# Coefficient broadcast loads and the last output store moved across segment boundaries in the attention-plus-MoE megakernel

A Trainium2 kernel in raw Bass, reviewed for correctness before it was run.

## The reference

~~~python
import numpy as np
import jax
import jax.numpy as jnp
def _softmax(x, axis=-1):
    return jax.nn.softmax(x, axis=axis)
def _gelu(x):
    return jax.nn.gelu(x, approximate=True)
def _silu(x):
    return jax.nn.silu(x)
def _sigmoid(x):
    return jax.nn.sigmoid(x)
def _layernorm(x, axis=-1, eps=1e-05):
    m = jnp.mean(x, axis=axis, keepdims=True)
    v = jnp.var(x, axis=axis, keepdims=True)
    return (x - m) / jnp.sqrt(v + eps)
def _scatter_add(tgt, idx, src, axis=0):
    return tgt.at[idx].add(src)
def _segment_sum(src, seg, n):
    return jax.ops.segment_sum(src, seg, n)
kernel_name = 'mk_seq_postln_d1_jaxref_r8_61ddaf'
def setup_inputs(seed: int=0):
    np.random.seed(seed)
    _w = jnp.asarray
    def _L0_attn_setup():
        import jax, jax.numpy as jnp
        import numpy as np
        key = jax.random.key(seed)
        ks = jax.random.split(key, 5)
        B, S, D = (2, 256, 128)
        scale = 0.02
        return {'x': jax.random.normal(ks[0], (B, S, D), dtype=jnp.float32), 'q_proj_weight': jax.random.normal(ks[1], (D, D), dtype=jnp.float32) * scale, 'k_proj_weight': jax.random.normal(ks[2], (D, D), dtype=jnp.float32) * scale, 'v_proj_weight': jax.random.normal(ks[3], (D, D), dtype=jnp.float32) * scale, 'o_proj_weight': jax.random.normal(ks[4], (D, D), dtype=jnp.float32) * scale}
    _L0_attn_in = _L0_attn_setup()
    def _L0_ffn_setup():
        import jax, jax.numpy as jnp
        import numpy as np
        H = 128
        I = 64
        E = 64
        G = 8
        TOPK_GROUP = 4
        K = 8
        I_SH = 128
        SCALE = 2.5
        def _route(x, router_w, e_bias):
            T = x.shape[0]
            scores = jax.nn.sigmoid(x.astype(jnp.float32) @ router_w.T.astype(jnp.float32))
            sfc = jax.lax.stop_gradient(scores) + e_bias[None, :]
            group_scores = jax.lax.top_k(sfc.reshape(T, G, E // G), 2)[0].sum(-1)
            _, gidx = jax.lax.top_k(group_scores, TOPK_GROUP)
            gmask = jax.nn.one_hot(gidx, G, dtype=sfc.dtype).sum(1)
            smask = jnp.repeat(gmask, E // G, axis=1)
            masked = jnp.where(smask > 0, sfc, 0.0)
            _, topk_idx = jax.lax.top_k(masked, K)
            w = jnp.take_along_axis(scores, topk_idx, axis=1)
            w = w / (w.sum(-1, keepdims=True) + 1e-20)
            return (topk_idx, w * SCALE)
        key = jax.random.key(seed)
        ks = jax.random.split(key, 9)
        s = 0.02
        return {'hidden_states': jax.random.normal(ks[0], (2, 128, H), jnp.float32), 'router_w': jax.random.normal(ks[1], (E, H), jnp.float32) * s, 'e_bias': jnp.zeros((E,), jnp.float32), 'Wg': jax.random.normal(ks[2], (E, H, I), jnp.float32) * s, 'Wu': jax.random.normal(ks[3], (E, H, I), jnp.float32) * s, 'Wd': jax.random.normal(ks[4], (E, I, H), jnp.float32) * s, 'SWg': jax.random.normal(ks[5], (H, I_SH), jnp.float32) * s, 'SWu': jax.random.normal(ks[6], (H, I_SH), jnp.float32) * s, 'SWd': jax.random.normal(ks[7], (I_SH, H), jnp.float32) * s}
    _L0_ffn_in = _L0_ffn_setup()
    _d = {'L0_attn_x': _L0_attn_in['x'], 'L0_attn_q_proj_weight': _L0_attn_in['q_proj_weight'], 'L0_attn_k_proj_weight': _L0_attn_in['k_proj_weight'], 'L0_attn_v_proj_weight': _L0_attn_in['v_proj_weight'], 'L0_attn_o_proj_weight': _L0_attn_in['o_proj_weight'], 'L0_ffn_router_w': _L0_ffn_in['router_w'], 'L0_ffn_e_bias': _L0_ffn_in['e_bias'], 'L0_ffn_Wg': _L0_ffn_in['Wg'], 'L0_ffn_Wu': _L0_ffn_in['Wu'], 'L0_ffn_Wd': _L0_ffn_in['Wd'], 'L0_ffn_SWg': _L0_ffn_in['SWg'], 'L0_ffn_SWu': _L0_ffn_in['SWu'], 'L0_ffn_SWd': _L0_ffn_in['SWd']}
    _x0 = _d['L0_attn_x']
    _d['L0_attn_x'] = jax.random.normal(jax.random.fold_in(jax.random.key(seed), 1), (8, 512, 128), dtype=_x0.dtype)
    del _x0
    return _d
def reference(L0_attn_x, L0_attn_q_proj_weight, L0_attn_k_proj_weight, L0_attn_v_proj_weight, L0_attn_o_proj_weight, L0_ffn_router_w, L0_ffn_e_bias, L0_ffn_Wg, L0_ffn_Wu, L0_ffn_Wd, L0_ffn_SWg, L0_ffn_SWu, L0_ffn_SWd):
    def _L0_attn_ref(x, q_proj_weight, k_proj_weight, v_proj_weight, o_proj_weight):
        import jax, jax.numpy as jnp
        import numpy as np
        num_heads = 16
        B, S, d_in = x.shape
        d_k = q_proj_weight.shape[0]
        head_size = d_k // num_heads
        def split_heads(t):
            return t.reshape(B, S, num_heads, head_size).transpose(0, 2, 1, 3)
        q = split_heads(jnp.einsum('bsd,kd->bsk', x, q_proj_weight))
        k = split_heads(jnp.einsum('bsd,kd->bsk', x, k_proj_weight))
        v = split_heads(jnp.einsum('bsd,kd->bsk', x, v_proj_weight))
        scale = jnp.float32(head_size) ** (-0.5)
        scores = jnp.einsum('bhtc,bhkc->bhtk', q, k) * scale
        causal = jnp.tril(jnp.ones((S, S), dtype=bool))
        scores = jnp.where(causal, scores, -jnp.inf)
        attn = jax.nn.softmax(scores, axis=-1)
        out = jnp.einsum('bhtk,bhkc->bhtc', attn, v)
        out = out.transpose(0, 2, 1, 3).reshape(B, S, d_k)
        return jnp.einsum('bsv,dv->bsd', out, o_proj_weight)
    def _L0_ffn_ref(hidden_states, router_w, e_bias, Wg, Wu, Wd, SWg, SWu, SWd):
        import jax, jax.numpy as jnp
        import numpy as np
        H = 128
        I = 64
        E = 64
        G = 8
        TOPK_GROUP = 4
        K = 8
        I_SH = 128
        SCALE = 2.5
        def _route(x, router_w, e_bias):
            T = x.shape[0]
            scores = jax.nn.sigmoid(x.astype(jnp.float32) @ router_w.T.astype(jnp.float32))
            sfc = jax.lax.stop_gradient(scores) + e_bias[None, :]
            group_scores = jax.lax.top_k(sfc.reshape(T, G, E // G), 2)[0].sum(-1)
            _, gidx = jax.lax.top_k(group_scores, TOPK_GROUP)
            gmask = jax.nn.one_hot(gidx, G, dtype=sfc.dtype).sum(1)
            smask = jnp.repeat(gmask, E // G, axis=1)
            masked = jnp.where(smask > 0, sfc, 0.0)
            _, topk_idx = jax.lax.top_k(masked, K)
            w = jnp.take_along_axis(scores, topk_idx, axis=1)
            w = w / (w.sum(-1, keepdims=True) + 1e-20)
            return (topk_idx, w * SCALE)
        orig_shape = hidden_states.shape
        x = hidden_states.reshape(-1, orig_shape[-1])
        T = x.shape[0]
        topk_idx, topk_w = _route(x, router_w, e_bias)
        coef = jnp.zeros((T, E), topk_w.dtype).at[jnp.arange(T)[:, None], topk_idx].add(topk_w)
        g = jnp.einsum('th,ehi->tei', x, Wg)
        u = jnp.einsum('th,ehi->tei', x, Wu)
        h = jax.nn.silu(g) * u * coef[:, :, None]
        moe_out = jnp.einsum('tei,eih->th', h, Wd)
        shared = jax.nn.silu(x @ SWg) * (x @ SWu) @ SWd
        return (moe_out + shared).reshape(orig_shape)
    x = L0_attn_x
    x = _layernorm(x + _L0_attn_ref(x, L0_attn_q_proj_weight, L0_attn_k_proj_weight, L0_attn_v_proj_weight, L0_attn_o_proj_weight), axis=-1)
    x = _layernorm(x + _L0_ffn_ref(x, L0_ffn_router_w, L0_ffn_e_bias, L0_ffn_Wg, L0_ffn_Wu, L0_ffn_Wd, L0_ffn_SWg, L0_ffn_SWu, L0_ffn_SWd), axis=-1)
    return x
_drawn_inputs = setup_inputs
def setup_inputs(seed=0):
    import zlib
    import numpy as np
    out = dict(_drawn_inputs(seed))
    spreads = {'L0_ffn_e_bias': (0.0, 0.8)}
    factors = {'L0_attn_q_proj_weight': 8.0,
     'L0_attn_k_proj_weight': 8.0,
     'L0_attn_v_proj_weight': 8.0,
     'L0_attn_o_proj_weight': 8.0,
     'L0_ffn_router_w': 8.0,
     'L0_ffn_Wg': 8.0,
     'L0_ffn_Wu': 8.0,
     'L0_ffn_Wd': 8.0,
     'L0_ffn_SWg': 8.0,
     'L0_ffn_SWu': 8.0,
     'L0_ffn_SWd': 8.0}
    for name, (base, spread) in spreads.items():
        noise = np.random.default_rng([zlib.crc32(name.encode()), seed]).standard_normal(out[name].shape)
        drawn = base * np.exp(spread * noise) if base else spread * noise
        out[name] = jnp.asarray(drawn.astype(out[name].dtype))
    for name, factor in factors.items():
        out[name] = (out[name] * factor).astype(out[name].dtype)
    return out
~~~

## The kernel before

This version passed the check below.

Parts that the change does not touch are left out, as marked.

~~~python
import math
from contextlib import ExitStack
import concourse.bass as bass
from concourse import mybir
F32 = mybir.dt.float32
F32R = mybir.dt.float32r
BF16 = mybir.dt.bfloat16
ALU = mybir.AluOpType
ACT = mybir.ActivationFunctionType
AX_X = mybir.AxisListType.X
P = 128
B, S, D = 8, 512, 128
NH, C = 16, 8
NT = S // P
E, I = 64, 64
PAIRS = E * I // P
SHARED = 0
UNITS = PAIRS + 1
NG = 8
GE = E // NG
TK_STEPS = 20
CONSTS = 5
TOPG, TOPK = 4, 8
ROUTE_SCALE = 2.5
EPS = 1e-5
HG = 4
GROUPS = NH // HG
SPLIT_BY_DVE = 3
CHUNKS = 5
PARTS = 3
QK_ROWS = PARTS * PARTS * C
STACK = 96
VW = C + 1
VPAD = NH * VW + 32 - VW
BIG = 3.0e38
FOUND = 1.0e38
HEAD_COLS = 1280
KB_AT = (0, 512, 1024, 896)
ST_PARTS = ((0,), (1, 3), (2,))
MX_PARTS = ((0, 1), (2,), (3,))
def attention_places(max_at, st_at, pace, proj_at, stack_at, tail_at, tk_pace):
    out = [(proj_at - 3.4, "ld", 0), (proj_at, "q", 0), (proj_at + 1, "k", 0), (proj_at + 2, "v", 0),
           (tail_at - 4, "ldtok", 0)]
    for step in range(2):
        out += [(proj_at + 0.5 + 0.4 * step, "qsplit", step),
                (proj_at + 1.5 + 0.4 * step, "ksplit", step)]
    for g in range(GROUPS):
        last = HG * (g + 1) * pace
        out += [(stack_at[g] + 0.02, "rs", g),
                (max_at + last + 0.42 * pace, "mT", g),
                (st_at + last + 0.1 * pace, "pv", g), (st_at + last + 0.42 * pace, "ot", g),
                (st_at + last + 0.54 * pace, "on", g)]
        for step in range(4):
            out.append((max_at + last + (0.12 * step - 0.12) * pace, "mn", 4 * g + step))
    for h in range(NH):
        for part, off in enumerate((0.05, 0.33, 0.55)):
            out.append((max_at + (h + off) * pace, "mx", 3 * h + part))
        for part, off in enumerate((0.2, 0.45, 0.7)):
            out.append((st_at + (h + off) * pace, "st", 3 * h + part))
        out.append((st_at + (h + 0.72) * pace, "mask", h))
    for after_tail, kind, i in ((0.1, "attT", 0), (1.1, "oproj", 0), (1.4, "ln", 0), (1.6, "ln", 1),
                                (1.8, "ln", 2), (2.15, "x1", 0), (2.8, "x1T", 0), (3.7, "router", 0)):
        out.append((tail_at + after_tail, kind, i))
    for step in range(TK_STEPS):
        out.append((tail_at + 4.1 + tk_pace * step, "tk", step))
    out.append((tail_at + 4.3 + tk_pace * TK_STEPS, "coefT", 0))
    return out
STEADY = attention_places(-54, -43, 2, -60, (-57, -56.8, -51.9, -43.9), -10, 0.23)
PACKED = {0: attention_places(5, 12, 1, 0, (2.1, 2.2, 2.3, 2.4), 29, 0.15),
          1: attention_places(23, 31, 1, 14, (19, 23, 24.1, 28.1), 60, 0.15)}
BEYOND = 2.5
def moe_places():
    out = []
    for u in range(UNITS):
        out += [(u, "g", u), (u + 0.25, "u", u), (u + 0.3, "a", u), (u + 0.55, "b", u),
                (u + 2.2, "d", u)]
        if u != SHARED:
            out.append((u + 0.6, "h", u))
    for j in range(PAIRS // 2):
        out.append((2 * j - 1.35 if j else -0.7, "c", j))
    out += [(UNITS + 1.25, "fin", 0), (UNITS + 1.7, "finT", 0), (UNITS + 1.8, "ln", 3),
            (UNITS + 2.1, "ln", 4), (UNITS + 2.4, "ln", 5), (UNITS + 2.8, "finx", 0)]
    return out
def order(first_step, last_step, batches):
    out = []
    for n in batches:
        for at, kind, i in STEADY:
            if first_step <= math.floor(n + (at - BEYOND) / UNITS) <= last_step:
                out.append((n * UNITS + at, kind, n, i))
        if first_step <= n <= last_step:
            out += [(n * UNITS + at, kind, n, i) for at, kind, i in moe_places()]
    return [(kind, n, i) for _, kind, n, i in sorted(out, key=lambda x: x[0])]
def prologue_order():
    here = set(order(-2, -1, range(B)))
    out = [(at, kind, n, i) for n in PACKED for at, kind, i in PACKED[n] if (kind, n, i) in here]
    assert len(out) == len(here)
    out += [(at, "wld", 0, j) for j, at in enumerate((-3, -2.9, 2.0, 2.41, 2.42))]
    out += [(at, "chunk", 0, j) for j, at in enumerate((2.21, 2.22, 2.23, 4, 5))]
    return [(kind, n, i) for _, kind, n, i in sorted(out, key=lambda x: x[0])]
BANK_SM = ("q", "k", "v", "mx", "mT")
BANK_O = ("pv", "ot", "attT", "oproj", "x1T", "router", "coefT", "finT")
LN = ("oproj", "finT")
class Segment:
    def __init__(self, tasks):
        self.tasks = tasks
        self.numbers = {}
        for kinds in (BANK_SM, BANK_O, LN, ("q", "k")) + tuple((k,) for k in {t[0] for t in tasks}):
            here = [t for t in tasks if t[0] in kinds]
            self.numbers[kinds] = {t: n + 1 for n, t in enumerate(here)}
    def nth(self, kinds, task):
        return self.numbers.get(kinds, {}).get(task, 0)
    def total(self, kinds):
        return len(self.numbers.get(kinds, {}))
def build(nc, x, xT, wqT, wkT, wvT, woT, rwT, bias, Wg, Wu, Wd, SWgu, SWd, ident, causal, out):
    x_tok = x.rearrange("(b t p) d -> b p t d", t=NT, p=P)
    out_tok = out.rearrange("(b t p) d -> b p t d", t=NT, p=P)
    q_rows_dram = nc.dram_tensor("q_rows_dram", [PARTS, PARTS, C, NH, S], BF16).ap()
    k_rows_dram = nc.dram_tensor("k_rows_dram", [PARTS, PARTS, C, NH, S], BF16).ap()
    coef_dram = nc.dram_tensor("coef_dram", [2, E, S], F32).ap()
    PRO = Segment(prologue_order())
    BODY = Segment(order(0, 1, range(B)))
    EPI = Segment(order(6, 7, range(B)))
    BODY_RUNS = (B - 2) // 2
    with ExitStack() as ctx:
        def sb(name, shape, dt=F32):
            return ctx.enter_context(nc.sbuf_tensor(name, shape, dt))
        def bank(name):
            return ctx.enter_context(nc.psum_tensor(name, [P, 512], F32))
        sems = []
        def sem(name):
            s = ctx.enter_context(nc.semaphore(name))
            sems.append(s)
            return s
        wg_hi, wg_lo = sb("wg_hi", [P, E * I], F32R), sb("wg_lo", [P, E * I], F32R)
        wu_hi, wu_lo = sb("wu_hi", [P, E * I], F32R), sb("wu_lo", [P, E * I], F32R)
        wd_sb = sb("wd_sb", [P, PAIRS * D])
        sgu_hi, sgu_lo = sb("sgu_hi", [P, 2 * P], F32R), sb("sgu_lo", [P, 2 * P], F32R)
        sd_sb = sb("sd_sb", [P, D])
# ... lines 139 to 178 left out
        merge_tmp = sb("merge_tmp", [P, NT * NG * 2])
        g_mask = sb("g_mask", [P, NT, NG])
        e_top = sb("e_top", [P, NT, 8])
        chosen = sb("chosen", [P, NT, E])
        w_sum = sb("w_sum", [P, NT])
        coef_T = sb("coef_T", [E, 2, S])
        x1_hi, x1_lo = sb("x1_hi", [P, 2, S], F32R), sb("x1_lo", [P, 2, S], F32R)
        hid = sb("hid", [P, 3, S])
        coef_b = sb("coef_b", [P, 2, 2, S])
        ffn_T = sb("ffn_T", [P, S])
        out_sb = sb("out_sb", [P, NT, D])
        acc, pg, pu, ob = bank("acc"), bank("pg"), bank("pu"), bank("ob")
        sm_bank = bank("sm0"), bank("sm1")
        st_bank = bank("st0"), bank("st1")
        x_in = sem("x_in")
        xtok_in = sem("xtok_in")
        sm_full, sm_free = sem("sm_full"), sem("sm_free")
        ob_full, ob_free = sem("ob_full"), sem("ob_free")
        part1_done = sem("part1_done")
        parts_done = sem("parts_done")
        parts_stored = sem("parts_stored")
        stacked = [sem(f"stacked{g}") for g in range(GROUPS)]
        maxparts_done = sem("maxparts_done")
        maxrows_in = [sem(f"maxrows_in{g}") for g in range(GROUPS)]
        st_full, exp_done = sem("st_full"), sem("exp_done")
        probs_ready = sem("probs_ready")
        var_done, rstd_done, x1_done = sem("var_done"), sem("rstd_done"), sem("x1_done")
        x1hi_done, coef_done = sem("x1hi_done"), sem("coef_done")
        coef_stored = sem("coef_stored")
        c_in = [sem(f"c_in{j}") for j in range(2)]
        g_full, u_full, d_full = sem("g_full"), sem("u_full"), sem("d_full")
        tanh_done, a_done, b_done = sem("tanh_done"), sem("a_done"), sem("b_done")
        h_done = sem("h_done")
        acc_free = sem("acc_free")
        out_ready, out_stored = sem("out_ready"), sem("out_stored")
        dve_step = sem("dve_step")
        wqkv_in = sem("wqkv_in")
        w_in = sem("w_in")
        id_in = sem("id_in")
        split_in = [sem(f"split_in{j}") for j in range(CHUNKS)]
        hi_done = sem("hi_done")
        lo_done = sem("lo_done")
        waiting_free = sem("waiting_free")
        zero_done = sem("zero_done")
        const_done = sem("const_done")
        seg_done = ctx.enter_context(nc.semaphore("seg_done"))
        seg_go = ctx.enter_context(nc.semaphore("seg_go"))
        seg_ack = ctx.enter_context(nc.semaphore("seg_ack"))
        wide = E * I // 2
        waiting = probs[:, :, :].rearrange("p h c -> p (h c)")
        chunks = [(SWgu, sgu_hi[:, :], sgu_lo[:, :], hid[:, 0, 0:2 * P])]
        for cols, place in ((slice(0, wide), waiting), (slice(wide, 2 * wide), wd_sb)):
            chunks += [(Wg[:, cols], wg_hi[:, cols], wg_lo[:, cols], place[:, 0:wide]),
                       (Wu[:, cols], wu_hi[:, cols], wu_lo[:, cols], place[:, wide:2 * wide])]
        assert len(chunks) == CHUNKS
        small = [(wo_sb, woT), (rw_sb, rwT), (bias_sb, bias.unsqueeze(0).to_broadcast([P, E])), (sd_sb, SWd)]
        block = ctx.enter_context(nc.Block())
        def after(eng, seg, s, kinds, task, per=1):
            n = seg.nth(kinds, task)
            if n:
                eng.wait_ge(s, n * per)
        def bank_free(eng, seg, s, kinds, task, banks=1):
            n = seg.nth(kinds, task) - banks
            if n > 0:
                eng.wait_ge(s, n)
        def sm_of(seg, task):
            return sm_bank[seg.nth(BANK_SM, task) % 2]
        def group_nth(seg, kind, n, g):
            return sum(t[0] == kind and t[2] == g and t[1] <= n for t in seg.tasks)
        def end_segment(eng):
            eng.drain().then_inc(seg_done, 1)
            eng.wait_ge(seg_go, 1)
            eng.sem_inc(seg_ack, 1)
        def run(eng, tasks_of, last_too=False):
            tasks_of(PRO, 0)
# ... lines 254 to 259 left out
        def _(sp):
            for dst, src in ((wq_sb, wqT), (wk_sb, wkT), (wv_sb, wvT)):
                sp.dma_start(dst[:, :], src).then_inc(wqkv_in, 16)
            def tasks(seg, base):
                for kind, n, i in seg.tasks:
# ... lines 265 to 268 left out
                    if kind == "ld":
                        after(sp, seg, sm_full, BANK_SM, ("v", n - 1, 0))
                        sp.dma_start(xT_sb[:, :], xT[base + n]).then_inc(x_in, 16)
                    if kind == "ldtok":
                        after(sp, seg, ob_free, BANK_O, ("oproj", n - 1, 0))
                        sp.dma_start(xtok_sb[:, :, :], x_tok[base + n]).then_inc(xtok_in, 16)
                    if kind == "q" and seg is PRO and n == 0:
                        sp.dma_start(id_sb[:, :], ident).then_inc(id_in, 16)
# ... lines 277 to 283 left out
                    if kind in ("qsplit", "ksplit") and i == 1:
                        kind = kind[0]
                        after(sp, seg, parts_done, ("q", "k"), (kind, n, 0))
                        for g in range(GROUPS):
                            if seg.nth(("rs",), ("rs", n - 1, g)):
                                sp.wait_ge(stacked[g], 16 * 2 * group_nth(seg, "rs", n - 1, g))
                        for p in range(PARTS):
                            dst = q_rows_dram[p] if kind == "q" else k_rows_dram[:, p]
                            sp.dma_start(dst.rearrange("o c h t -> (c h) o t"),
                                         qk_parts[:, kind == "k", p, :].unsqueeze(1).to_broadcast([P, PARTS, S]))\
                                .then_inc(parts_stored, 16)
                    if kind == "rs" and seg is PRO and (n, i) == (0, 0):
                        sp.wait_ge(zero_done, 2)
                        sp.wait_ge(const_done, 1)
                    if kind == "rs":
                        after(sp, seg, parts_stored, ("q", "k"), ("k", n, 0), 16 * PARTS)
                        after(sp, seg, st_full, ("st",), ("st", n - 1, 3 * (HG * i + HG) - 1))
                        hs = slice(HG * i, HG * i + HG)
                        for stack, dram in ((q_stack, q_rows_dram), (k_stack, k_rows_dram)):
                            sp.dma_start(stack[0:QK_ROWS, hs, :], dram[:, :, :, hs].rearrange("a b c h t -> (a b c) h t"))\
                                .then_inc(stacked[i], 16)
                    if kind == "mT":
                        after(sp, seg, sm_free, BANK_SM, (kind, n, i))
                        dst = q_stack[QK_ROWS:QK_ROWS + PARTS, HG * i:HG * i + HG, :]
                        sp.dma_start(dst.rearrange("p h (t q) -> p (h t) q", q=P), max_rows[:, :])\
                            .then_inc(maxrows_in[i], 16)
                    if kind == "coefT":
                        after(sp, seg, ob_free, BANK_O, task)
                        sp.dma_start(coef_dram[par], coef_T[:, par, :]).then_inc(coef_stored, 16)
                    if kind == "c":
                        after(sp, seg, coef_stored, ("coefT",), ("coefT", n, 0), 16)
                        before = ("h", n, 2 * i - 2) if i >= 2 else ("h", n - 1, UNITS - 3 + 2 * i)
                        after(sp, seg, h_done, ("h",), before)
                        src = coef_dram[par, 4 * i:4 * i + 4].rearrange("(e j) t -> e (j t)", e=2)
                        sp.dma_start(coef_b[:, i % 2, :, :].rearrange("p j t -> p (j t)"),
                                     src.unsqueeze(0).to_broadcast([I, 2, 2 * S])).then_inc(c_in[i % 2], 16)
                    if kind == "finx":
                        after(sp, seg, out_ready, ("finx",), (kind, n, i))
                        sp.dma_start(out_tok[base + n], out_sb[:, :, :]).then_inc(out_stored, 16)
            def finish(seg, last=False):
                if seg is PRO:
                    sp.wait_ge(w_in, 16 * (len(small) + 1))
                for s, kinds, per in ((x_in, ("ld",), 16), (xtok_in, ("ldtok",), 16),
                                      (parts_stored, ("q", "k"), 16 * PARTS),
                                      (coef_stored, ("coefT",), 16), (out_stored, ("finx",), 16)):
                    if seg.total(kinds):
                        sp.wait_ge(s, seg.total(kinds) * per)
                for g in range(GROUPS):
                    for s, kind, per in ((stacked[g], "rs", 16 * 2), (maxrows_in[g], "mT", 16)):
                        many = sum(t[0] == kind and t[2] == g for t in seg.tasks)
                        if many:
                            sp.wait_ge(s, many * per)
                if last:
                    return
                sp.wait_ge(seg_done, 4)
                sp.sem_clear(range(sems[0].num, sems[-1].num + 1))
                sp.sem_clear(seg_done)
                sp.sem_inc(seg_go, 1)
                sp.wait_ge(seg_ack, 4)
                sp.sem_clear(seg_go)
                sp.sem_clear(seg_ack)
            tasks(PRO, 0)
            finish(PRO)
            with sp.Fori(0, BODY_RUNS) as i:
                tasks(BODY, i * 2)
                finish(BODY)
            tasks(EPI, 0)
            finish(EPI, last=True)
        @block.tensor
        def _(pe):
            def split_products(psum, hi, lo, par, first=True):
                pe.matmul(psum[:, :], hi, x1_hi[:, par, :], start=True, stop=False)
                pe.matmul(psum[:, :], hi, x1_lo[:, par, :], start=False, stop=False)
                return pe.matmul(psum[:, :], lo, x1_hi[:, par, :], start=False, stop=True)
            def tasks(seg, base):
                for kind, n, i in seg.tasks:
                    task = (kind, n, i)
                    par = n % 2
                    if kind in BANK_SM:
                        bank_free(pe, seg, sm_free, BANK_SM, task, banks=2)
                        sm = sm_of(seg, task)
                    if kind in BANK_O:
                        bank_free(pe, seg, ob_free, BANK_O, task)
                    if kind == "q" and seg is PRO and n == 0:
                        pe.wait_ge(wqkv_in, 16 * 3)
                    if kind == "mx" and seg is PRO and (n, i) == (0, 0):
                        pe.wait_ge(const_done, CONSTS)
                        pe.wait_ge(zero_done, 2)
                        pe.wait_ge(w_in, 16 * len(small))
                    if kind in ("q", "k"):
                        after(pe, seg, x_in, ("ld",), ("ld", n, 0), 16)
                        w = wq_sb if kind == "q" else wk_sb
                        pe.matmul(sm[:, :], w[:, :], xT_sb[:, :], start=True, stop=True).then_inc(sm_full, 1)
                    if kind == "v":
# ... lines 378 to 381 left out
                    if kind == "mx":
                        h, part = divmod(i, 3)
                        if i % (3 * HG) == 0 and seg.nth(("rs",), ("rs", n, h // HG)):
                            pe.wait_ge(stacked[h // HG], 16 * 2 * group_nth(seg, "rs", n, h // HG))
                        col = 0
# ... lines 387 to 397 left out
                    if kind == "st":
                        h, part = divmod(i, 3)
                        if i % (3 * HG) == 0 and seg.nth(("mT",), ("mT", n, h // HG)):
                            pe.wait_ge(maxrows_in[h // HG], 16 * group_nth(seg, "mT", n, h // HG))
                        bank_free(pe, seg, exp_done, ("st",), task, banks=2)
# ... lines 403 to 430 left out
                    if kind == "oproj" or kind == "router":
                        lhs, rhs, wide = (ev, wo_sb, D) if kind == "oproj" else (x1T, rw_sb, E)
                        for t in range(NT):
                            mm = pe.matmul(ob[:, t * wide:(t + 1) * wide], lhs[:, t * P:(t + 1) * P], rhs[:, :],
                                           start=True, stop=True)
                        mm.then_inc(ob_full, 1)
                    if kind == "coefT":
                        after(pe, seg, coef_done, ("coefT",), task)
                        for t in range(NT):
                            mm = pe.transpose(ob[0:E, t * P:(t + 1) * P], chosen[:, t, :], id_sb[:, :])
                        mm.then_inc(ob_full, 1)
                    if kind == "g":
                        bank_free(pe, seg, a_done, ("g",), task)
                        after(pe, seg, ob_free, BANK_O, ("x1T", n, 0))
                        w = slice((i - 1) * P, i * P)
                        hi, lo = (sgu_hi[:, 0:P], sgu_lo[:, 0:P]) if i == SHARED else (wg_hi[:, w], wg_lo[:, w])
                        split_products(pg, hi, lo, par).then_inc(g_full, 1)
                    if kind == "u":
                        bank_free(pe, seg, b_done, ("u",), task)
                        w = slice((i - 1) * P, i * P)
                        hi, lo = (sgu_hi[:, P:2 * P], sgu_lo[:, P:2 * P]) if i == SHARED else (wu_hi[:, w], wu_lo[:, w])
                        split_products(pu, hi, lo, par).then_inc(u_full, 1)
                    if kind == "d":
                        if i == SHARED:
                            after(pe, seg, b_done, ("b",), ("b", n, i))
                            after(pe, seg, acc_free, ("fin",), ("fin", n - 1, 0))
                        else:
                            after(pe, seg, h_done, ("h",), ("h", n, i))
                        w = sd_sb[:, :] if i == SHARED else wd_sb[:, (i - 1) * D:i * D]
                        pe.matmul(acc[:, :], w, hid[:, i % 3, :], start=(i == 0), stop=(i == UNITS - 1))\
                            .then_inc(d_full, 1)
            run(pe, tasks)
        @block.scalar
        def _(act):
            def tasks(seg, base):
                for kind, n, i in seg.tasks:
                    task = (kind, n, i)
# ... lines 468 to 476 left out
                    if kind == "st":
# ... lines 478 to 481 left out
                        if part == 0 and h % HG == 0:
                            before = ("pv", n, h // HG - 1) if h else ("pv", n - 1, GROUPS - 1)
                            after(act, seg, ob_full, BANK_O, before)
                        wide = sum(S - kb * P for kb in ST_PARTS[part])
                        at = KB_AT[ST_PARTS[part][0]]
                        act.activation(probs[:, h % HG, at:at + wide], st_bank[i % 2][:, 0:wide], ACT.Exp,
                                       scale=C ** -0.5).then_inc(exp_done, 1)
                    if kind in ("pv", "attT"):
                        after(act, seg, ob_full, BANK_O, task)
                        act.activation(ev[:, :], ob[:, :], ACT.Copy).then_inc(ob_free, 1)
                    if kind == "x1T":
                        after(act, seg, ob_full, BANK_O, task)
                        act.activation(x1T[:, :], ob[:, :], ACT.Copy)
                        after(act, seg, u_full, ("u",), ("u", n - 2, UNITS - 1))
                        act.activation(x1_hi[:, par, :], ob[:, :], ACT.Copy).then_inc(x1hi_done, 1)
                    if kind == "router":
                        after(act, seg, ob_full, BANK_O, task)
                        act.activation(th[:, :, :].rearrange("p t e -> p (t e)"), ob[:, 0:NT * E], ACT.Tanh,
                                       scale=0.5).then_inc(ob_free, 1)
                    if kind == "coefT":
                        after(act, seg, ob_full, BANK_O, task)
                        after(act, seg, coef_stored, ("coefT",), ("coefT", n - 2, 0), 16)
                        act.activation(coef_T[:, par, :], ob[0:E, :], ACT.Copy).then_inc(ob_free, 1)
                    if kind == "g":
                        after(act, seg, g_full, ("g",), task)
                        before = ("d", n, i - 3) if i >= 3 else ("d", n - 1, UNITS + i - 3)
                        after(act, seg, d_full, ("d",), before)
                        act.activation(hid[:, i % 3, :], pg[:, :], ACT.Tanh, scale=0.5).then_inc(tanh_done, 1)
                    if kind == "fin":
                        after(act, seg, d_full, ("d",), ("d", n, UNITS - 1))
                        after(act, seg, ob_full, BANK_O, ("finT", n - 1, 0))
                        act.activation(ffn_T[:, :], acc[:, :], ACT.Copy).then_inc(acc_free, 1)
            run(act, tasks)
        @block.gpsimd
        def _(pool):
            pool.memset(k_stack[64:STACK, :, :], 1.0).then_inc(zero_done, 1)
            pool.wait_ge(zero_done, 1)
            pool.memset(v_sb[:, :, :, :], 0.0).then_inc(zero_done, 1)
            def tasks(seg, base):
                for kind, n, i in seg.tasks:
                    task = (kind, n, i)
# ... lines 523 to 526 left out
                    if kind == "mask":
                        after(pool, seg, exp_done, ("st",), ("st", n, 3 * i + 2))
                        blocks = probs[:, i % HG, :].rearrange("p (a b) -> p a b", b=P)
                        for diagonal in (blocks[:, 0:5:4, :], blocks[:, 7:9, :]):
                            ins = pool.affine_select(out=diagonal, in_=diagonal, compare_op=ALU.is_ge, fill=0.0,
                                                     base=0, pattern=[[0, 2], [1, P]], channel_multiplier=-1)
                        ins.then_inc(probs_ready, 1)
                    if kind == "ln" and i % 3 == 2:
                        after(pool, seg, var_done, LN, ("oproj" if i == 2 else "finT", n, 0))
                        pool.tensor_tensor(rstd[:, :], var_eps[:, :], half_power[:, :], ALU.pow)\
                            .then_inc(rstd_done, 1)
                    if kind == "h":
                        after(pool, seg, b_done, ("b",), ("b", n, i))
                        half, j = divmod(i - 1, 2)
                        many = sum(t[0] == "c" and (t[1], t[2]) <= (n, half) and t[2] % 2 == half % 2
                                   for t in seg.tasks)
                        if many and seg.nth(("c",), ("c", n, half)):
                            pool.wait_ge(c_in[half % 2], 16 * many)
                        pool.tensor_tensor(hid[:, i % 3, :], hid[:, i % 3, :], coef_b[:, half % 2, j, :], ALU.mult)\
# ... lines 546 to 548 left out
        def _(dve):
# ... lines 550 to 569 left out
            def norm_step(seg, i, task):
# ... lines 571 to 575 left out
                elif i == 1:
# ... lines 577 to 579 left out
                    done(last, "ln")
                else:
                    ready("ln")
                    dve.tensor_scalar(var_eps[:, :], mv[:, :, 1], EPS, None, ALU.add).then_inc(var_done, 1)
# ... lines 584 to 593 left out
            def merge(many, hi, lo, hi_out, lo_out):
                m = many // 2
                dve.tensor_tensor(merge_tmp[:, 0:m], *pairs_of(lo, many), ALU.max)
                dve.tensor_tensor(hi_out[:, 0:m], *pairs_of(hi, many), ALU.max)
                return dve.tensor_tensor(lo_out[:, 0:m], *pairs_of(hi, many), ALU.min)
            def merge_rest(many, lo_out):
                m = many // 2
                return dve.tensor_tensor(lo_out[:, 0:m], lo_out[:, 0:m], merge_tmp[:, 0:m], ALU.max)
            def each_tile(f):
                for t in range(NT):
                    last = f(t)
                return last
            def routing_step(i):
# ... lines 607 to 612 left out
                elif i == 2:
                    dve.tensor_tensor(pair_hi[:, :], *pairs_of(sfc, NT * E), ALU.max)
                    last = dve.tensor_tensor(pair_lo[:, :], *pairs_of(sfc, NT * E), ALU.min)
                elif i == 3:
# ... lines 617 to 626 left out
                elif i == 8:
                    last = each_tile(lambda t: dve.max(g_top[:, t, :], gs[:, t, 0:NG]))
                elif i == 9:
                    last = dve.tensor_copy(g_keep[:, :, 0:TOPG], g_top[:, :, 0:TOPG])
# ... lines 631 to 637 left out
                elif i == 13:
                    last = each_tile(lambda t: dve.max(e_top[:, t, :], sfc[:, t * E:(t + 1) * E]))
                elif i == 14:
                    last = each_tile(lambda t: dve.match_replace(chosen[:, t, :], e_top[:, t, :],
# ... lines 642 to 649 left out
                elif i == 18:
                    last = dve.reciprocal(w_sum[:, :], w_sum[:, :])
                else:
                    dve.scalar_tensor_tensor(chosen[:, :, :], chosen[:, :, :], 0.5 * ROUTE_SCALE,
                                             w_sum[:, :].unsqueeze(2).to_broadcast([P, NT, E]),
# ... lines 655 to 657 left out
            def tasks(seg, base):
                steps[0] = 0
                last_of.clear()
                for kind, n, i in seg.tasks:
# ... lines 662 to 672 left out
                    if kind in ("qsplit", "ksplit"):
                        parts = qk_parts[:, kind == "ksplit"]
                        if i == 0:
                            after(dve, seg, sm_free, BANK_SM, (kind[0], n, 0))
                            done(dve.tensor_copy(parts[:, 1, :], rest[:, :]), kind)
                        else:
                            ready(kind)
                            dve.tensor_tensor(parts[:, 2, :], rest[:, :], parts[:, 1, :], ALU.subtract)\
# ... lines 681 to 693 left out
                    if kind == "mx":
# ... lines 695 to 697 left out
                        for qb in MX_PARTS[part]:
                            wide = (qb + 1) * P
                            last = dve.tensor_tensor_reduce(
                                out=max_out[:, seg.nth(BANK_SM, task) % 2, col:col + wide],
                                in0=sm_of(seg, task)[:, col:col + wide], in1=causal_sb[:, S - wide:S],
                                scale=1.0, scalar=-BIG, op0=ALU.add, op1=ALU.max,
                                accum_out=row_max[:, h // HG % 2, h % HG, qb:qb + 1])
                            col += wide
                        last.then_inc(sm_free, 1)
                    if kind == "mn":
# ... lines 708 to 716 left out
                        elif step == 2:
                            ready("mn")
                            done(dve.tensor_copy(max_parts[:, 1, :], max_rest[:, :]), "mn")
                        else:
                            ready("mn")
                            dve.tensor_tensor(max_parts[:, 2, :], max_rest[:, :], max_parts[:, 1, :],
                                              ALU.subtract).then_inc(maxparts_done, 1)
                    if kind == "mT":
                        after(dve, seg, sm_full, BANK_SM, task)
                        before = ("mT", n, i - 1) if i else ("mT", n - 1, GROUPS - 1)
                        if seg.nth(("mT",), before):
                            dve.wait_ge(maxrows_in[before[2]], 16 * group_nth(seg, *before))
                        dve.tensor_copy(max_rows[:, :], sm_of(seg, task)[0:PARTS * HG * NT, 0:P // 2].bitcast(BF16))\
# ... lines 730 to 738 left out
                        dve.tensor_tensor(dst, o[:, :, :, 0:C], rden[:, :, :].unsqueeze(3)
                                          .to_broadcast([P, NT, HG, C]), ALU.mult).then_inc(ob_free, 1)
                    if kind == "oproj":
                        after(dve, seg, xtok_in, ("ldtok",), ("ldtok", n, 0), 16)
                        add_residual(seg, task, xtok_sb[:, :, :])
                    if kind == "ln":
                        norm_step(seg, i % 3, ("oproj" if i < 3 else "finT", n, 0))
                    if kind == "x1":
                        normalise(seg, ("oproj", n, 0), x1[:, par], x1_done)
                    if kind == "x1T":
                        after(dve, seg, x1hi_done, ("x1T",), task)
                        dve.tensor_tensor(x1_lo[:, par, :], ob[:, :], x1_hi[:, par, :].bitcast(F32),
                                          ALU.subtract).then_inc(ob_free, 1)
                    if kind == "tk":
                        if i == 0:
                            after(dve, seg, ob_free, BANK_O, ("router", n, 0))
                        else:
                            ready("tk")
                        routing_step(i)
                    if kind == "a":
                        after(dve, seg, tanh_done, ("g",), ("g", n, i))
                        dve.scalar_tensor_tensor(hid[:, i % 3, :], hid[:, i % 3, :], 1.0, pg[:, :],
                                                 ALU.add, ALU.mult).then_inc(a_done, 1)
                    if kind == "b":
                        after(dve, seg, a_done, ("a",), ("a", n, i))
                        after(dve, seg, u_full, ("u",), ("u", n, i))
                        if i == SHARED:
                            ins = dve.scalar_tensor_tensor(hid[:, i % 3, :], hid[:, i % 3, :], 0.5, pu[:, :],
                                                           ALU.mult, ALU.mult)
                        else:
                            ins = dve.tensor_tensor(hid[:, i % 3, :], hid[:, i % 3, :], pu[:, :], ALU.mult)
                        ins.then_inc(b_done, 1)
                    if kind == "finT":
                        add_residual(seg, task, x1[:, par])
                    if kind == "finx":
                        after(dve, seg, out_stored, ("finx",), ("finx", n - 1, 0), 16)
                        normalise(seg, ("finT", n, 0), out_sb, out_ready)
            run(dve, tasks)
def kernel(**inputs):
    import numpy as np
    import concourse.bacc as bacc
    from concourse.bass_utils import run_bass_kernel_spmd
    a = {k.removeprefix("L0_attn_").removeprefix("L0_ffn_"): np.asarray(v) for k, v in inputs.items()}
    quads = {k: a[k].reshape(E // 4, 2, 2, *a[k].shape[1:]) for k in ("Wg", "Wu", "Wd")}
    arrays = {
        "x": a["x"].reshape(B * S, D),
        "xT": a["x"].transpose(0, 2, 1),
        **{f"w{n}T": a[f"{n}_proj_weight"].reshape(NH, C, D).transpose(1, 0, 2).reshape(D, D).T for n in "qk"},
         "wvT": a["v_proj_weight"].T,
        "woT": a["o_proj_weight"].T, "rwT": a["router_w"].T, "bias": a["e_bias"],
        "Wg": quads["Wg"].transpose(3, 0, 2, 4, 1).reshape(D, E * I),
        "Wu": quads["Wu"].transpose(3, 0, 2, 4, 1).reshape(D, E * I),
        "Wd": quads["Wd"].transpose(3, 1, 0, 2, 4).reshape(P, PAIRS * D),
        "SWgu": np.concatenate([a["SWg"], a["SWu"]], axis=1), "SWd": a["SWd"],
        "ident": np.eye(P, dtype=np.float32),
        "causal": np.where(np.arange(S)[None, :] > np.arange(P)[:, None] + S - P, -BIG, 0.0).astype(np.float32),
    }
    arrays = {k: np.ascontiguousarray(v) for k, v in arrays.items()}
    nc = bacc.Bacc("TRN2", target_bir_lowering=False, num_devices=1)
    aps = {k: nc.dram_tensor(f"in_{k}", v.shape, mybir.dt.from_np(v.dtype), kind="ExternalInput").ap()
           for k, v in arrays.items()}
    out = nc.dram_tensor("out_0", (B * S, D), F32, kind="ExternalOutput").ap()
    build(nc, out=out, **aps)
    r = run_bass_kernel_spmd(nc, [{f"in_{k}": v for k, v in arrays.items()}], core_ids=[0])
    return r.results[0]["out_0"].reshape(B, S, D)
~~~

## The change

The change shortens the drain between segments. The first two coefficient broadcasts of each batch ("c" 0 and 1) join the attention schedule, so they are issued in the step before the expert loop that uses them, and `BEYOND` rises from 2.5 to 4.5. The second output store of a segment gets its own semaphore, `last_stored`, so the segment end no longer waits for it. The next segment's first "finx" waits for it instead.

~~~diff
--- before.py
+++ after.py
@@ -63,30 +63,31 @@
         out.append((tail_at + after_tail, kind, i))
     for step in range(TK_STEPS):
         out.append((tail_at + 4.1 + tk_pace * step, "tk", step))
     out.append((tail_at + 4.3 + tk_pace * TK_STEPS, "coefT", 0))
+    out += [(max(-0.7, out[-1][0] + 0.1), "c", 0), (max(0.3, out[-1][0] + 0.2), "c", 1)]
     return out
 STEADY = attention_places(-54, -43, 2, -60, (-57, -56.8, -51.9, -43.9), -10, 0.23)
 PACKED = {0: attention_places(5, 12, 1, 0, (2.1, 2.2, 2.3, 2.4), 29, 0.15),
           1: attention_places(23, 31, 1, 14, (19, 23, 24.1, 28.1), 60, 0.15)}
-BEYOND = 2.5
+BEYOND = 4.5
 def moe_places():
     out = []
     for u in range(UNITS):
         out += [(u, "g", u), (u + 0.25, "u", u), (u + 0.3, "a", u), (u + 0.55, "b", u),
                 (u + 2.2, "d", u)]
         if u != SHARED:
             out.append((u + 0.6, "h", u))
-    for j in range(PAIRS // 2):
-        out.append((2 * j - 1.35 if j else -0.7, "c", j))
+    for j in range(2, PAIRS // 2):
+        out.append((2 * j - 1.35, "c", j))
     out += [(UNITS + 1.25, "fin", 0), (UNITS + 1.7, "finT", 0), (UNITS + 1.8, "ln", 3),
             (UNITS + 2.1, "ln", 4), (UNITS + 2.4, "ln", 5), (UNITS + 2.8, "finx", 0)]
     return out
 def order(first_step, last_step, batches):
     out = []
     for n in batches:
         for at, kind, i in STEADY:
-            if first_step <= math.floor(n + (at - BEYOND) / UNITS) <= last_step:
+            if first_step <= math.floor(n + max((at - BEYOND) / UNITS, -2)) <= last_step:
                 out.append((n * UNITS + at, kind, n, i))
         if first_step <= n <= last_step:
             out += [(n * UNITS + at, kind, n, i) for at, kind, i in moe_places()]
     return [(kind, n, i) for _, kind, n, i in sorted(out, key=lambda x: x[0])]
@@ -210,8 +211,9 @@
         tanh_done, a_done, b_done = sem("tanh_done"), sem("a_done"), sem("b_done")
         h_done = sem("h_done")
         acc_free = sem("acc_free")
         out_ready, out_stored = sem("out_ready"), sem("out_stored")
+        last_stored = ctx.enter_context(nc.semaphore("last_stored"))
         dve_step = sem("dve_step")
         wqkv_in = sem("wqkv_in")
         w_in = sem("w_in")
         id_in = sem("id_in")
@@ -318,23 +320,31 @@
                         sp.dma_start(coef_b[:, i % 2, :, :].rearrange("p j t -> p (j t)"),
                                      src.unsqueeze(0).to_broadcast([I, 2, 2 * S])).then_inc(c_in[i % 2], 16)
                     if kind == "finx":
                         after(sp, seg, out_ready, ("finx",), (kind, n, i))
-                        sp.dma_start(out_tok[base + n], out_sb[:, :, :]).then_inc(out_stored, 16)
+                        if seg.nth(("finx",), task) == 1:
+                            sp.sem_clear(last_stored)
+                        sp.dma_start(out_tok[base + n], out_sb[:, :, :])\
+                            .then_inc(last_stored if seg.nth(("finx",), task) == 2 else out_stored, 16)
             def finish(seg, last=False):
                 if seg is PRO:
                     sp.wait_ge(w_in, 16 * (len(small) + 1))
                 for s, kinds, per in ((x_in, ("ld",), 16), (xtok_in, ("ldtok",), 16),
                                       (parts_stored, ("q", "k"), 16 * PARTS),
-                                      (coef_stored, ("coefT",), 16), (out_stored, ("finx",), 16)):
+                                      (coef_stored, ("coefT",), 16)):
                     if seg.total(kinds):
                         sp.wait_ge(s, seg.total(kinds) * per)
                 for g in range(GROUPS):
                     for s, kind, per in ((stacked[g], "rs", 16 * 2), (maxrows_in[g], "mT", 16)):
                         many = sum(t[0] == kind and t[2] == g for t in seg.tasks)
                         if many:
                             sp.wait_ge(s, many * per)
+                if seg.total(("finx",)):
+                    sp.wait_ge(out_stored, 16)
+                else:
+                    sp.sem_inc(last_stored, 16)
                 if last:
+                    sp.wait_ge(last_stored, 16)
                     return
                 sp.wait_ge(seg_done, 4)
                 sp.sem_clear(range(sems[0].num, sems[-1].num + 1))
                 sp.sem_clear(seg_done)
@@ -770,9 +780,9 @@
                         ins.then_inc(b_done, 1)
                     if kind == "finT":
                         add_residual(seg, task, x1[:, par])
                     if kind == "finx":
-                        after(dve, seg, out_stored, ("finx",), ("finx", n - 1, 0), 16)
+                        dve.wait_ge(last_stored if seg.nth(("finx",), task) == 1 else out_stored, 16)
                         normalise(seg, ("finT", n, 0), out_sb, out_ready)
             run(dve, tasks)
 def kernel(**inputs):
     import numpy as np
~~~

## The check

The check is the build for the chip, then a run in the instruction-level simulator with its race detector on. The run must end, and the outputs must be finite and agree with the reference within bounds. The ways it can end:

A. it passes
B. a data race: two accesses to the same memory (SBUF, PSUM or DRAM) that nothing orders, a PSUM bank conflict among them
C. a semaphore race: a wait that different increments can meet, or an increment or clear that is not ordered with a wait and can change what the wait sees
D. deadlock or hang: instructions wait on each other for ever, whether the build finds the cycle, the simulator stops, or the run times out
E. NaN or inf turns up in an output or on the way
F. wrong values: finite, but they differ from the reference by more than the check allows
G. a read of memory that was never written or still holds another tile's data, or an access out of bounds
H. the build refuses the kernel: no space, an operand or instruction that the hardware rules do not allow, or a check of the builder such as low-precision accumulation
I. the chip stops the program with an error

## The review, before the run

**Schedule arithmetic.** `UNITS` is 33. In `STEADY`, "coefT" is at -1.1, so "c" 0 is at -0.7 and "c" 1 at 0.3. Both give step n-1. "ld" at -63.4 would give -2.06, and the new `max(..., -2)` holds it at n-2. The segment cut inside attention moves from -30.5 to -28.5. That carries "mn" 8..11, "mT" 2, "mx" 36..38 and "st" 19..21 one segment earlier. Their cross-segment waits are guarded by `seg.nth`, and `finish` waits for `stacked` and `maxrows_in`. Safe. `PACKED` is built by the same function, so the length assert holds.

**coef_b slot reuse.** "c" 0 waits for "h" (n-1, 30) and "c" 1 for "h" (n-1, 32). These are the last readers of slots 0 and 1 and lie in the same segment, or there is no earlier reader (PRO). Safe. `coefT` and "c" 0/1 also share a segment, so the `coef_stored` wait is present.

**coef_b landing: not closed.** Batch 0's "c" 0 and 1 are now in PRO, and batch 2's are at the end of BODY. Their reader is "h" in the next segment, where `if many and seg.nth(("c",), ("c", n, half))` is false for halves 0 and 1. Pool therefore does not wait there.

The wait would have to be in `finish`. The DMA semaphores it waits for before the clear are `w_in` (in PRO), `x_in`, `xtok_in`, `parts_stored`, `coef_stored`, `stacked`, `maxrows_in` and `out_stored`, never `c_in`. Before the change every `c_in` increment was awaited by a Pool "h" in its own segment, and Pool's drain preceded the clear.

In PRO the two loads sit at 36.4 and 36.5, after "mT" 2 of batch 1 at 35.42. They are SP's last DMAs, so no later transfer on that queue is awaited either. The Trainium skill ("DMA: Bandwidth & Descriptors") says only the full completion count shows that data has landed.

Two things follow:
- `sp.sem_clear(range(sems[0].num, sems[-1].num + 1))` clears `c_in[0]` and `c_in[1]` with nothing ordering it after the DMA's +16. A late +16 would meet BODY's `wait_ge(c_in[0], 16)` for half 2 in place of "c" 2's own.
- Pool's first "h" of BODY reads `coef_b` with no order after the DMA write.

**last_stored: a second fault.** It is kept out of the `sems` list, but it is allocated between `out_stored` and `dve_step`. The clear goes by number from `sems[0]` to `sems[-1]` (`const_done`). With numbers handed out in ascending order, as that range presumes, `last_stored` lies inside it. `seg_done`, `seg_go` and `seg_ack` are safe only because they are allocated after all the others.

In `finish(PRO)`, `sp.sem_inc(last_stored, 16)` is followed by the range clear, so the value returns to 0. DVE's first "finx" in BODY then waits for 16. SP starts an output store only after `out_ready`, which that same "finx" produces. This hangs if the run gets that far (position 35.8 of BODY).

**Rest of the output path.** If `last_stored` survived the clear, the counts would work. The first "finx" waits for 16 and SP clears it after `out_ready`. The second "finx" waits for `out_stored` at 16, and EPI ends with a wait on `last_stored`. `out_sb` reuse would be ordered.

**Shapes, PSUM, numerics.** No operand, bank or arithmetic changes. Bank parity follows in-segment counts, and the compute engines drain at each boundary.

**Least trust:** the segment end in `finish`, where in-flight `c_in` increments meet the range clear. It comes first in time, at the end of PRO. Pool's unordered read follows early in BODY, and the `last_stored` hang comes near the end of batch 0. If the detector does not object to the clear, the `coef_b` read is next. If neither is flagged, the hang is certain.

Chances: A 2%, B 28%, C 36%, D 30%, E 1%, F 1%, G 1%, H 1%, I 0%.

Forecast: C

## The result

The version failed with a semaphore race.

~~~text
SemaphoreRace: SP (I-161) clears semaphore 127:c_in0 from 16 to 0 but is not ordered after these increments of it, which may then land after it:
  SP (I-143) (incremented it to 16)
~~~

## The repair

A later version passed the same check. Against the failing version:

~~~diff
--- before.py
+++ after.py
@@ -206,31 +206,31 @@
         var_done, rstd_done, x1_done = sem("var_done"), sem("rstd_done"), sem("x1_done")
         x1hi_done, coef_done = sem("x1hi_done"), sem("coef_done")
         coef_stored = sem("coef_stored")
         c_in = [sem(f"c_in{j}") for j in range(2)]
         g_full, u_full, d_full = sem("g_full"), sem("u_full"), sem("d_full")
         tanh_done, a_done, b_done = sem("tanh_done"), sem("a_done"), sem("b_done")
         h_done = sem("h_done")
         acc_free = sem("acc_free")
         out_ready, out_stored = sem("out_ready"), sem("out_stored")
-        last_stored = ctx.enter_context(nc.semaphore("last_stored"))
         dve_step = sem("dve_step")
         wqkv_in = sem("wqkv_in")
         w_in = sem("w_in")
         id_in = sem("id_in")
         split_in = [sem(f"split_in{j}") for j in range(CHUNKS)]
         hi_done = sem("hi_done")
         lo_done = sem("lo_done")
         waiting_free = sem("waiting_free")
         zero_done = sem("zero_done")
         const_done = sem("const_done")
         seg_done = ctx.enter_context(nc.semaphore("seg_done"))
         seg_go = ctx.enter_context(nc.semaphore("seg_go"))
+        last_stored = ctx.enter_context(nc.semaphore("last_stored"))
         seg_ack = ctx.enter_context(nc.semaphore("seg_ack"))
         wide = E * I // 2
         waiting = probs[:, :, :].rearrange("p h c -> p (h c)")
         chunks = [(SWgu, sgu_hi[:, :], sgu_lo[:, :], hid[:, 0, 0:2 * P])]
         for cols, place in ((slice(0, wide), waiting), (slice(wide, 2 * wide), wd_sb)):
             chunks += [(Wg[:, cols], wg_hi[:, cols], wg_lo[:, cols], place[:, 0:wide]),
                        (Wu[:, cols], wu_hi[:, cols], wu_lo[:, cols], place[:, wide:2 * wide])]
         assert len(chunks) == CHUNKS
         small = [(wo_sb, woT), (rw_sb, rwT), (bias_sb, bias.unsqueeze(0).to_broadcast([P, E])), (sd_sb, SWd)]
@@ -332,18 +332,22 @@
                                       (parts_stored, ("q", "k"), 16 * PARTS),
                                       (coef_stored, ("coefT",), 16)):
                     if seg.total(kinds):
                         sp.wait_ge(s, seg.total(kinds) * per)
                 for g in range(GROUPS):
                     for s, kind, per in ((stacked[g], "rs", 16 * 2), (maxrows_in[g], "mT", 16)):
                         many = sum(t[0] == kind and t[2] == g for t in seg.tasks)
                         if many:
                             sp.wait_ge(s, many * per)
+                for half in range(2):
+                    many = sum(t[0] == "c" and t[2] % 2 == half for t in seg.tasks)
+                    if many:
+                        sp.wait_ge(c_in[half], 16 * many)
                 if seg.total(("finx",)):
                     sp.wait_ge(out_stored, 16)
                 else:
                     sp.sem_inc(last_stored, 16)
                 if last:
                     sp.wait_ge(last_stored, 16)
                     return
                 sp.wait_ge(seg_done, 4)
                 sp.sem_clear(range(sems[0].num, sems[-1].num + 1))
~~~

## Which parts matter

Each of these was run through the same check:

- only the part of the repair at lines 228 to 228 (from `seg_ack = ctx.enter_context(nc.semaphore("seg_ack"))`) of the failing version: was refused by the build ("AssertionError: semaphore name "last_stored" already allocated /   line 812, in kernel: build(nc, out=out, **aps) /   line 228, in build: last_stored = ctx.enter_context(nc.semaphore("last_stored"))")
- only the part of the repair at lines 341 to 341 (from `if seg.total(("finx",)):`) of the failing version: deadlocked ("DeadlockException: Deadlock detected! / simulate(): machine quiescent with 5 timeline(s) still parked — deadlock: /   core 0 I-1800: parked on SemWait { wait: SyncWait { sync_type: semaphore, id: 103, ant_name: Some("sm_free"), wait_mode: sem_ge_imm, wait_value: Some(52), wait_reg: None }, receive_overhead_ns: 12 }")
- the repair without its part at lines 215 to 215 (from `last_stored = ctx.enter_context(nc.semaphore("last_stored"))`) of the failing version: was refused by the build ("AssertionError: semaphore name "last_stored" already allocated /   line 816, in kernel: build(nc, out=out, **aps) /   line 228, in build: last_stored = ctx.enter_context(nc.semaphore("last_stored"))")
- the repair without its part at lines 341 to 341 (from `if seg.total(("finx",)):`) of the failing version: failed with a semaphore race, as before

## Why

**The fault that was reported.** The change puts "c" 0 and "c" 1 into the attention schedule, so each batch's first two `coef_b` loads are placed one step earlier than its expert loop, which for even batches (a segment holds two steps) is one segment before the "h" tasks that read them. In PRO only batch 0's pair falls inside the segment: one load on `c_in[0]` (packed position 36.4) and one on `c_in[1]` (36.5).

The only waits on `c_in` in the printed code are Pool's, behind `if many and seg.nth(("c",), ("c", n, half))`. PRO has no "h" of batch 0, so nothing there waits for either load. `finish(PRO)` in the failing version waits on other semaphores but never on `c_in`, and then runs `sp.sem_clear(range(sems[0].num, sems[-1].num + 1))`.

That is the tool's message. `c_in0` goes "from 16 to 0", and 16 is exactly the one PRO load of that slot; a BODY segment would hold 16 loads per slot. In this run the increment had landed before the clear, but nothing guaranteed that. SP issued both the DMA and the clear, but issuing in order does not order the DMA's completion.

The same gap left Pool's first "h" tasks of BODY reading `coef_b` with no wait on the load. No run isolates that read.

**A second, hidden fault.** `last_stored` is not in `sems`, but the clear goes by number. Counting creations from `x_in`, `sm_free` is the 4th and `c_in0` the 28th. The tool prints 103 and 127, so numbers ascend in creation order. That makes `last_stored` 139, inside the cleared range. PRO's `sp.sem_inc(last_stored, 16)` is therefore wiped before BODY starts.

The run with only the `finish` part of the repair shows the consequence: the race is gone and a deadlock appears, with a wait for `sm_free` at 52. In BODY's task order, batch 0's "finx" stands at 35.8. Before it lie 51 `BANK_SM` tasks:
- batch 1: "mx" 39–47 and "mT" 3, which is 10;
- batch 2: "q", "k", "v", "mx" 0–35 and "mT" 0 and 1, which is 41.

After it come "mx" 36 (36.1) and "mx" 37 (36.66), then "mT" 2 (36.84) as the 54th. PE must see 54 − 2 = 52 frees before that 54th task. The 52nd free is DVE's for "mx" 36, which stands behind DVE's "finx". That "finx" waits for `last_stored` at 16, which is 0. SP can store only after `out_ready`, which the same "finx" gives. The tool prints one of the five parked waits, so DVE's wait is inferred from this count.

**The repair.** The new loop, `sp.wait_ge(c_in[half], 16 * many)`, makes SP see every load complete before the clear. SP raises `seg_go` only afterwards, so Pool's reads in the next segment are ordered too. This is a cure, not silence. Moving `last_stored` between `seg_go` and `seg_ack` takes it out of the cleared range, so its 16 survives.

The move alone ("the repair without its part at lines 341") still fails with the semaphore race. The wait alone deadlocks. The full repair passes, so both are needed. The two build refusals come from applying half of the move, which allocates the name twice; they say nothing about either fault.

`BEYOND`, the `max(..., -2)` clamp, the split of the output store and DVE's new wait are unchanged in the passing version. Moving the loads early was sound once they were awaited.

## On a chip

Both faults would do harm, though the first only if a load finishes late: a `c_in` increment landing after the clear could satisfy BODY's first wait on that slot too early, and Pool could multiply by stale coefficients, giving finite wrong values with no error. This rests on the code and on the Trainium skill page "DMA: Bandwidth & Descriptors", by which only the full completion count shows that data has landed. The wiped `last_stored` would hang the kernel on a chip as well, by the code; no chip run is shown.

## The review in hindsight

The review forecast C and named the cause. The deciding step was to list what `finish` waits for and observe "never `c_in`", then see that Pool's guard is false for halves 0 and 1, so that the range clear has nothing ordering it after the +16. The reported value of 16 matches its account of one load per slot in PRO.

It also found the second fault, and the wait-only run confirms the hang. Its premise that numbers ascend is borne out by the printed 103 and 127. It ranked the two correctly by time, the clear at the end of PRO and the hang near the end of batch 0.

There is one small gap. Its list of tasks that move with the cut omits "mask" 6, which stands at −29.56, between −30.5 and −28.5. This is harmless, because "st" 20, whose exponent it waits for, stands at −29.6 and moves with it. Its ranking of the `coef_b` read as next in line is untested, since the run with the wait repairs both.

## What to carry to other kernels

When a load that SP issues is moved ahead of a segment boundary, find where its completion is awaited; if the consumer's wait was conditional on being in the same segment, either put the boundary's clear behind a wait for the full count, or keep the semaphore out of that clear and await it in the next segment, as `last_stored` is here. When a semaphore must survive a clear that goes by number range, compare its allocated number with the range; keeping it out of a Python list does not keep it out of the range. After the first report is fixed, run again: here the race hid a certain deadlock.
